# A change to a kernel

A Trainium2 kernel in Tile for eight cores. Each change is traced through the code before it is run; then its result is given, and at the end why.

## The inputs

From the reference program:

~~~python
kernel_name = 'mk_adj_preln_d1_adj_r2_890202'
_drawn_inputs = setup_float32
def setup_float32(seed: int=0):
    np.random.seed(seed)
    _w = jnp.asarray
    def _rec_inputs():
        import jax
        import jax.numpy as jnp
        _gk = jax.random.key(0)
        x = -0.0005207 + 1.001 * jax.random.normal(jax.random.fold_in(_gk, 1), (8192, 128), jnp.float32)
        _a = jax.random.bernoulli(jax.random.fold_in(_gk, 2), 0.000976562, (8192, 8192))
        _a = jnp.logical_or(_a, jnp.swapaxes(_a, -1, -2))
        _a = jnp.logical_or(_a, jnp.eye(8192, dtype=bool))
        _af = _a.astype(jnp.float32)
        _af = _af * jax.random.uniform(jax.random.fold_in(_gk, 3), (8192, 8192), jnp.float32, 0.05, 1)
        adj = _af
        return (x, adj)
    x, adj = _rec_inputs()
    def _L0_gnn_setup():
        import jax, jax.numpy as jnp
        import numpy as np
        N = 8192
        IN_DIM = 128
        OUT_DIM = 128
        def _message(X, A, W):
            deg = jnp.sum(A, axis=1, keepdims=True)
            A_norm = A / jnp.where(deg > 0, deg, 1.0)
            return A_norm @ X @ W
        key = jax.random.key(0)
        k1, k2, k3, k4 = jax.random.split(key, 4)
        X = jax.random.normal(k1, (N, IN_DIM), dtype=jnp.float32)
        A = jax.random.uniform(k2, (N, N), dtype=jnp.float32)
        W_in = jax.random.normal(k3, (IN_DIM, OUT_DIM), dtype=jnp.float32) / np.sqrt(IN_DIM)
        W_out = jax.random.normal(k4, (IN_DIM, OUT_DIM), dtype=jnp.float32) / np.sqrt(IN_DIM)
        return {'X': X, 'A': A, 'W_in': W_in, 'W_out': W_out}
    _L0_gnn_all = _L0_gnn_setup()
    _L0_gnn_in = {k: v for k, v in _L0_gnn_all.items() if k in ('W_in', 'W_out')}
    del _L0_gnn_all
    return {'x': x, 'adj': adj, 'L0_gnn_W_in': _L0_gnn_in['W_in'], 'L0_gnn_W_out': _L0_gnn_in['W_out']}
def setup_float32(seed=0):
    import zlib
    import numpy as np
    out = dict(_drawn_inputs(seed))
    spreads = {}
    factors = {}
    for name, (base, spread) in spreads.items():
        noise = np.random.default_rng([zlib.crc32(name.encode()), seed]).standard_normal(out[name].shape)
        drawn = base * np.exp(spread * noise) if base else spread * noise
        out[name] = jnp.asarray(drawn.astype(out[name].dtype))
    for name, factor in factors.items():
        out[name] = (out[name] * factor).astype(out[name].dtype)
    return out
def setup_inputs():
    return {k: jnp.asarray(v).astype(jnp.bfloat16) for k, v in setup_float32(0).items()}
~~~

## The kernel

This version passes the check below.

~~~python
import concourse.bass as bass
import concourse.tile as tile
from concourse import mybir
from concourse.masks import make_identity
from concourse.replica_groups import get_cc_xor_peer_info
from contextlib import ExitStack
FP32 = mybir.dt.float32
BF16 = mybir.dt.bfloat16
U32 = mybir.dt.uint32
ALU = mybir.AluOpType
ACTF = mybir.ActivationFunctionType
GROUPS = [list(range(8))]
EPS = 1e-5
W = 130
RING = 6
def input_shard_spec():
    return {}
def kernel(tc, ins, outs):
    nc = tc.nc
    x, adj = ins["x"], ins["adj"]
    w_in, w_out = ins["L0_gnn_W_in"], ins["L0_gnn_W_out"]
    out = outs[0]
    with ExitStack() as es:
        const = es.enter_context(tc.tile_pool(name="const", bufs=1))
        lpool = es.enter_context(tc.tile_pool(name="lpool", bufs=RING))
        tpool = es.enter_context(tc.tile_pool(name="tpool", bufs=2))
        spool = es.enter_context(tc.tile_pool(name="spool", bufs=3))
        zpool = es.enter_context(tc.tile_pool(name="zpool", bufs=2))
        ps = es.enter_context(
            tc.tile_pool(name="ps", bufs=1, space=bass.MemoryType.PSUM)
        )
        xs = const.tile([128, 4, 256], BF16, name="xs")
        xv = x[:, :].rearrange("(g k c q s) d -> c k g q (s d)", g=4, k=4, c=8, s=2)
        def load_x(eng, core, k):
            return eng.dma_start(
                out=xs[:, k, :],
                in_=xv[bass.ds(core, 1), k, :, :, :].rearrange("o g q e -> (o g) q e"),
            )
        av = adj[:, :].rearrange(
            "(a t c r s) (g k j) -> c t k g r s a j", a=4, t=4, c=8, s=2, g=4, k=4
        )
        gran = [(kp, t2) for kp in range(4) for t2 in range(4)]
        lt = {n: lpool.tile([128, 2, 4, 512], BF16, name="lt") for n in gran[0:2]}
        index = nc.sync.alloc_register("core_index")
        for arm in tc.SwitchCoreId([mybir.EngineType.SP, mybir.EngineType.Pool], n=512):
            rank = arm.logical % 8
            for k, eng in ((0, nc.sync), (1, nc.gpsimd)):
                eng.dma_start(out=xs[:, k, :], in_=xv[rank, k, :, :, :])
            for kp, t2 in gran[0:2]:
                for s in range(2):
                    for g in range(4):
                        nc.sync.dma_start(
                            out=lt[kp, t2][32 * g : 32 * g + 32, s, :, :],
                            in_=av[rank, t2, kp, g, :, s, :, :],
                        )
            nc.sync.dma_start(out=xs[:, 2, :], in_=xv[rank, 2, :, :, :])
            nc.sync.reg_mov(index, rank)
        pid = nc.sync.snap(index, min_val=0, max_val=7)
        wi = const.tile([128, 128], BF16, name="wi")
        wo = const.tile([128, 128], BF16, name="wo")
        epst = const.tile([128, 1], FP32, name="epst")
        nc.gpsimd.memset(epst[:], EPS)
        warm = const.tile([128, 1], FP32, name="warm")
        nc.scalar.activation(warm[:], epst[:], ACTF.Sqrt)
        def load(kp, t2):
            t = lpool.tile([128, 2, 4, 512], BF16, name="lt")
            lt[kp, t2] = t
            for g in range(4):
                nc.sync.dma_start(
                    out=t[32 * g : 32 * g + 32, :, :, :],
                    in_=av[bass.ds(pid, 1), t2, kp, g, :, :, :, :].rearrange(
                        "o r s a j -> (o r) s a j"
                    ),
                )
        idle = const.tile([128, 512], BF16, name="idle")
        nc.vector.memset(idle[:], 0.0)
        def keep_warm(n):
            pw = ps.tile([128, 512], FP32, name="z3")
            for _ in range(n):
                nc.tensor.matmul(
                    pw[:], lhsT=idle[:, 0:128], rhs=idle[:], start=True, stop=True
                )
        keep_warm(9)
        ident = const.tile([128, 128], BF16, name="ident")
        make_identity(nc, ident[:])
        sel = const.tile([128, 2, 4, 32], BF16, name="sel")
        for a in range(2):
            rows = slice(64 * a, 64 * a + 64)
            nc.gpsimd.tensor_copy(
                sel[rows, :, :, :],
                ident[rows, rows]
                .rearrange("p (j r) -> p j r", j=2)[:, :, None, :]
                .to_broadcast([64, 2, 4, 32]),
            )
        nc.gpsimd.dma_start(out=wi[:], in_=w_in[:, :])
        gall = const.tile([128, 4, 8, 2 * W], BF16, name="gall")
        zrecv = [const.tile([128, 8, 256], BF16, name=f"zrecv{k}") for k in range(4)]
        oall = const.tile([128, 4, 8, 256], BF16, name="oall")
        cs = [const.tile([128, 8, 2, 2], FP32, name=f"cs{n}") for n in range(3)]
        crecv = [
            const.tile([128, 8, 2, 2], FP32, name=f"crecv{n}") for n in range(3)
        ]
        cc = es.enter_context(
            tc.collective(
                replica_groups=GROUPS,
                shared_outs=[gall[:], *[z[:] for z in zrecv], oall[:], *[c[:] for c in crecv]],
                sems=15,
            )
        )
        st = const.tile([128, 8, 6], FP32, name="st")
        mv = const.tile([128, 8, 2], FP32, name="mv")
        rstd = const.tile([128, 8], FP32, name="rstd")
        hh = spool.tile([128, 2, 8, 128], BF16, name="scr")
        hn, hT = hh[:, 0, :, :], hh[:, 1, :, :]
        h4 = const.tile([128, 4, 8, 128], BF16, name="h4")
        gmine = const.tile([128, 4, 2, W], BF16, name="gmine")
        nc.gpsimd.memset(gmine[:, :, :, 128:130], 1.0)
        def stats(kp):
            for t in (2 * kp, 2 * kp + 1):
                d0 = 128 * (t % 2)
                nc.vector.bn_stats(st[:, t, :], xs[:, kp, d0 : d0 + 128])
            for t in (2 * kp, 2 * kp + 1):
                nc.vector.bn_aggr(mv[:, t, :], st[:, t, :])
        def root(t0, t1):
            return nc.scalar.activation(
                rstd[:, t0:t1], mv[:, t0:t1, 1], ACTF.Sqrt, bias=epst[:]
            )
        def recip(t0, t1):
            return nc.vector.reciprocal(rstd[:, t0:t1], rstd[:, t0:t1])
        def scale(kp, eng):
            for t in (2 * kp, 2 * kp + 1):
                d0 = 128 * (t % 2)
                last = eng.tensor_scalar(
                    hn[:, t, :],
                    xs[:, kp, d0 : d0 + 128],
                    mv[:, t, 0:1],
                    rstd[:, t : t + 1],
                    op0=ALU.subtract,
                    op1=ALU.mult,
                )
            return last
        pts, phs, pgs = {}, {}, {}
        def turn(kps, bank):
            pts[kps] = ps.tile([128, 2 * len(kps), 128], BF16, name=bank)
            for n, kp in enumerate(kps):
                for s in range(2):
                    nc.tensor.transpose(
                        pts[kps][:, 2 * n + s, :], hn[:, 2 * kp + s, :], ident[:]
                    )
        def spread(kp, banks):
            for half in range(2):
                phs[kp, half] = ps.tile([128, 2, 256], FP32, name=banks[half])
            for j in range(2):
                for half in range(2):
                    rows = slice(64 * half, 64 * half + 64)
                    nc.tensor.matmul(
                        phs[kp, half][:, j, :],
                        lhsT=sel[rows, j, :, :].rearrange("p g r -> p (g r)"),
                        rhs=hn[rows, 2 * kp : 2 * kp + 2, :].rearrange(
                            "p t d -> p (t d)"
                        ),
                        start=True,
                        stop=True,
                        tile_position=(64 * half, 0),
                    )
        def keep_columns(kps):
            nc.scalar.activation(
                hT[:, 2 * kps[0] : 2 * kps[-1] + 2, :], pts[kps][:], ACTF.Relu
            )
        def keep_rows(kp, a2, on_dve=False):
            dst = h4[:, 2 * a2 : 2 * a2 + 2, 2 * kp : 2 * kp + 2, :].rearrange(
                "p a t d -> p a (t d)"
            )
            if on_dve:
                nc.vector.tensor_scalar(dst, phs[kp, a2][:], 0.0, None, op0=ALU.max)
            else:
                return nc.scalar.activation(dst, phs[kp, a2][:], ACTF.Relu)
        def project(kps, bank):
            pgs[kps] = ps.tile([128, len(kps), 2, 128], FP32, name=bank)
            for n, kp in enumerate(kps):
                for s in range(2):
                    nc.tensor.matmul(
                        pgs[kps][:, n, s, :],
                        lhsT=hT[:, 2 * kp + s, :],
                        rhs=wi[:],
                        start=True,
                        stop=True,
                    )
        def keep_projected(kps):
            nc.scalar.copy(
                gmine[:, kps[0] : kps[-1] + 1, :, 0:128], pgs[kps][:]
            )
        def follow(later, earlier, reason):
            tc.add_manual_dep(
                later.ins,
                earlier.ins.name,
                mybir.DependencyInfo(
                    mybir.DependencyClass.Sync, mybir.DependencyReason.DATA
                ),
                reason=reason,
            )
        def send_g(kp, behind=None):
            inc = cc.remote_dma_broadcast_einops(
                gall[:, kp, :, :],
                gmine[:, kp, :, :].rearrange("p s w -> p (s w)"),
                remote_sem=cc.sems[kp],
                repeat="R p f -> S p R f",
            )
            if behind is not None:
                follow(cc.last_trigger, behind, "the first loads go ahead of the exchange")
            cc.wait_inc(cc.sems[kp], inc, acquire=[gall[:, kp, :, :]])
        zb = {}
        tt = {}
        zs = {}
        yb = [None] * 3
        junk_a = const.tile([128, 1024], BF16, name="junk_a")
        junk_v = [const.tile([128, 512], BF16, name=f"junk_v{i}") for i in range(2)]
        xo = const.tile([128, 8, 128], FP32, name="xo")
        slot_of = {0: (2, 0), 1: (2, 1), 2: (0, 0), 3: (0, 1), 4: (1, 0), 5: (1, 1), 6: (2, 2), 7: (0, 2)}
        def y_of(i):
            bank, slot = slot_of[i]
            return yb[bank][:, slot, :]
        def do_z(kp, t2, ss=(0, 1)):
            if t2 == 0 and ss[0] == 0:
                zb[kp] = [ps.tile([128, 512], FP32, name=f"z{g}") for g in range(4)]
                zs[kp] = zpool.tile([128, 8, 256], BF16, name="zs")
            for s in ss:
                for a in range(4):
                    for g in range(4):
                        nc.tensor.matmul(
                            zb[kp][g][:],
                            lhsT=h4[32 * g : 32 * g + 32, a, 2 * t2 + s, :],
                            rhs=lt[kp, t2][32 * g : 32 * g + 32, s, a, :],
                            start=(t2 == 0 and s == 0 and a == 0),
                            stop=(t2 == 3 and s == 1 and a == 3),
                            tile_position=(32 * g, 0),
                        )
        def evac_z(kp):
            for g in range(4):
                dst = zs[kp][:, :, 64 * g : 64 * g + 64]
                src = zb[kp][g][:].rearrange("p (c j) -> p c j", c=8)
                nc.scalar.copy(dst, src)
        def do_t(kp, t2, bs=(0, 4)):
            if t2 == 0:
                tt[kp] = tpool.tile([128, 8, 1024, 2], BF16, name="tt")
            src = (
                lt[kp, t2][:]
                .rearrange("p s a j -> p (s a j)")
                .bitcast(U32)
                .rearrange("p (a b c) -> p b a c", a=8, b=8)
            )
            dst = (
                tt[kp][:]
                .rearrange("p b i s -> p (b i s)")
                .bitcast(U32)
                .rearrange("p (b t a r) -> p t b a r", b=8, t=4, a=8)
            )
            for b in bs:
                done = nc.vector.transpose(dst[:, t2, b : b + 4, :, :], src[:, b : b + 4, :, :])
            return done
        halved = {}
        def sum_at(kp, b, s, h):
            n, h = (0, kp) if kp < 2 else (kp - 1, h)
            return cs[n][:, b, h, s : s + 1]
        def rows_of(kp, h):
            return (0, 1024) if kp < 2 else (512 * h, 512 * h + 512)
        def halve(kp, bs, h=0):
            i0, i1 = rows_of(kp, h)
            half = (i1 - i0) // 2
            for b in bs:
                f = spool.tile([128, 512, 2], FP32, name="scr")
                nc.gpsimd.tensor_tensor(
                    f[:, 0:half, :],
                    tt[kp][:, b, i0 : i0 + half, :],
                    tt[kp][:, b, i0 + half : i1, :],
                    op=ALU.add,
                )
                halved[kp, b, h] = f[:, 0:half, :]
        def sum_on_act(kp, bs, h=0):
            i0, i1 = rows_of(kp, h)
            for b in bs:
                src = halved.get((kp, b, h), tt[kp][:, b, i0:i1, :])
                n = src.shape[1]
                for s in range(2):
                    junk = junk_a[:, n * (s % (1024 // n)) :][:, 0:n]
                    if (kp, b, h) in halved:
                        junk = src[:, :, s]
                    nc.scalar.activation(
                        junk,
                        src[:, :, s],
                        ACTF.Copy,
                        accum_out=sum_at(kp, b, s, h),
                    )
        def sum_on_dve(kp, bs, h=0):
            i0, i1 = rows_of(kp, h)
            half = (i1 - i0) // 2
            for b in bs:
                for s in range(2):
                    last = nc.vector.scalar_tensor_tensor(
                        junk_v[s][:, 0:half],
                        tt[kp][:, b, i0 : i0 + half, s],
                        1.0,
                        tt[kp][:, b, i0 + half : i1, s],
                        op0=ALU.mult,
                        op1=ALU.add,
                        accum_out=sum_at(kp, b, s, h),
                    )
            return last
        def send_z(kp, behind=None):
            inc = cc.remote_dma_broadcast_einops(
                zrecv[kp][:],
                zs[kp][:],
                remote_sem=cc.sems[4 + kp],
                rearrange="R p S f -> S p R f",
            )
            if behind is not None:
                follow(cc.last_trigger, behind, "the last loads go ahead")
            cc.wait_inc(cc.sems[4 + kp], inc, acquire=[zrecv[kp][:]])
        def send_c(n):
            dst = crecv[n][:].rearrange("p c h s -> p c (h s)")
            inc = cc.remote_dma_broadcast_einops(
                dst,
                cs[n][:].rearrange("p c h s -> p c (h s)"),
                remote_sem=cc.sems[12 + n],
                rearrange="R p S f -> S p R f",
            )
            cc.wait_inc(cc.sems[12 + n], inc, acquire=[dst])
        def do_y(kp, t2, tiles=(0, 1)):
            if yb[0] is None:
                for i in range(3):
                    yb[i] = ps.tile([128, 3, 129], FP32, name=f"y{i}")
            for b0 in (0, 4):
                for i in [2 * t2 + n for n in tiles]:
                    for b in range(b0, b0 + 4):
                        for s in range(2):
                            nc.tensor.matmul(
                                y_of(i),
                                lhsT=tt[kp][:, b, 128 * i : 128 * i + 128, s],
                                rhs=gall[:, kp, b, s * W : s * W + 129],
                                start=(kp == 0 and b == 0 and s == 0 and slot_of[i][1] == 0),
                                stop=(kp == 3 and b == 7 and s == 1),
                                skip_group_check=True,
                            )
        def guarded_reciprocal(dst, deg, in_psum):
            if in_psum:
                for n in range(deg.shape[1]):
                    one = slice(n, n + 1)
                    nc.vector.tensor_scalar(
                        dst[:, one],
                        deg[:, one],
                        0.0,
                        deg[:, one],
                        op0=ALU.is_le,
                        op1=ALU.max,
                    )
            else:
                nc.vector.scalar_tensor_tensor(
                    dst, deg, 0.0, deg, op0=ALU.is_le, op1=ALU.max
                )
            nc.vector.reciprocal(dst, dst)
        rc = const.tile([128, 8], FP32, name="rc")
        rr = const.tile([128, 8], FP32, name="rr")
        cdeg = const.tile([128, 8], FP32, name="cdeg")
        def do_rc(n):
            if n == 0:
                some = slice(0, 4)
                nc.vector.tensor_reduce(
                    cdeg[:, some].rearrange("p (k s) -> p k s", k=2),
                    crecv[n][:].rearrange("p c k s -> p k s c"),
                    axis=mybir.AxisListType.X,
                    op=ALU.add,
                )
            else:
                some = slice(2 * n + 2, 2 * n + 4)
                nc.vector.tensor_reduce(
                    cdeg[:, some],
                    crecv[n][:].rearrange("p c h s -> p s c h"),
                    axis=mybir.AxisListType.XY,
                    op=ALU.add,
                )
            guarded_reciprocal(rc[:, some], cdeg[:, some], False)
        zsum = const.tile([128, 4, 256], BF16, name="zsum")
        partial = {}
        def reduce_z(kp, levels=(0, 1, 2)):
            zr = zrecv[kp]
            if 0 in levels:
                partial[kp] = spool.tile([128, 4, 256], FP32, name="scr")
            f4 = partial[kp]
            if 0 in levels:
                nc.gpsimd.tensor_tensor(f4[:], zr[:, 0:4, :], zr[:, 4:8, :], op=ALU.add)
            if 1 in levels:
                nc.gpsimd.tensor_tensor(
                    f4[:, 0:2, :], f4[:, 0:2, :], f4[:, 2:4, :], op=ALU.add
                )
            if 2 in levels:
                nc.gpsimd.tensor_tensor(
                    zsum[:, kp, :], f4[:, 0, :], f4[:, 1, :], op=ALU.add
                )
        def do_xo(kp):
            if kp % 2 == 0:
                pzs[kp // 2] = ps.tile([128, 4, 128], FP32, name="m")
            pz = pzs[kp // 2]
            for s in range(2):
                nc.tensor.matmul(
                    pz[:, 2 * (kp % 2) + s, :],
                    lhsT=zsum[:, kp, :].rearrange("p (m s) -> p s m", s=2)[:, s, :],
                    rhs=wo[:],
                    start=True,
                    stop=True,
                )
        pzs = {}
        def keep_xo(kp):
            for s in range(2):
                nc.vector.scalar_tensor_tensor(
                    xo[:, 2 * kp + s, :],
                    pzs[kp // 2][:, 2 * (kp % 2) + s, :],
                    rc[:, 2 * kp + s : 2 * kp + s + 1],
                    xs[:, kp, 128 * s : 128 * s + 128],
                    op0=ALU.mult,
                    op1=ALU.add,
                )
        ov = out[:, :].rearrange("(g k c q s) d -> k g q c (s d)", g=4, k=4, c=8, s=2)
        def do_rr(tiles):
            bank, slot = slot_of[tiles[0]]
            guarded_reciprocal(
                rr[:, tiles[0] : tiles[-1] + 1],
                yb[bank][:, slot : slot + len(tiles), 128],
                True,
            )
        def finish_tile(i):
            kp, s = i // 2, i % 2
            nc.vector.scalar_tensor_tensor(
                oall[:, kp, 0, 128 * s : 128 * s + 128],
                y_of(i)[:, 0:128],
                rr[:, i : i + 1],
                xo[:, i, :],
                op0=ALU.mult,
                op1=ALU.add,
            )
        def finish_tiles(kp):
            do_rr((2 * kp, 2 * kp + 1))
            finish_tile(2 * kp)
            finish_tile(2 * kp + 1)
        def finish(kp):
            for arm in tc.SwitchCoreId([mybir.EngineType.Pool], n=512):
                rank = arm.logical % 8
                if rank == 0:
                    arrivals = 0
                    for r in range(1, 8):
                        to = get_cc_xor_peer_info(
                            arm.logical + r, r, node_id_4=arm.node_id_4
                        )
                        arrivals += bin(to.peer_dma_mask).count("1")
                    cc.wait_inc(
                        cc.sems[8 + kp], arrivals, acquire=[oall[:, kp, 1:8, :]]
                    )
                else:
                    to = get_cc_xor_peer_info(
                        arm.logical, rank, node_id_4=arm.node_id_4
                    )
                    cc.remote_dma(
                        oall[:, kp, rank, :],
                        oall[:, kp, 0, :],
                        remote_sem=cc.sems[8 + kp],
                        pid=to.peer_pid,
                        routing_id=to.peer_routing_id,
                        dma_engine_mask=to.peer_dma_mask,
                    )
        def write_out():
            with tc.If(pid == 0):
                for kp in range(4):
                    for g in range(4):
                        nc.sync.dma_start(
                            out=ov[kp, g, :, :, :],
                            in_=oall[32 * g : 32 * g + 32, kp, :, :],
                        )
        es.enter_context(
            tc.manual_schedule(
                engines={
                    mybir.EngineType.PE,
                    mybir.EngineType.DVE,
                    mybir.EngineType.Activation,
                    mybir.EngineType.Pool,
                }
            )
        )
        stats(0)
        root(0, 2)
        stats(1)
        root(2, 4)
        recip(0, 2)
        scale(0, nc.vector)
        recip(2, 4)
        scale(1, nc.vector)
        spread(0, ("y0", "m"))
        keep_rows(0, 0)
        keep_rows(0, 1, True)
        turn((0,), "y1")
        keep_columns((0,))
        keep_warm(3)
        project((0,), "y2")
        keep_projected((0,))
        spread(1, ("y0", "m"))
        turn((1,), "y1")
        send_g(0, keep_rows(1, 0))
        load_x(nc.sync, pid, 3)
        for n in range(2, 16):
            load(*gran[n])
        nc.gpsimd.dma_start(out=wo[:], in_=w_out[:, :])
        keep_rows(1, 1)
        keep_columns((1,))
        do_t(0, 0)
        do_z(0, 0)
        do_t(0, 1, (0,))
        stats(2)
        root(4, 6)
        recip(4, 6)
        scale(2, nc.vector)
        do_t(0, 1, (4,))
        do_z(0, 1)
        project((1,), "y1")
        keep_projected((1,))
        stats(3)
        root(6, 8)
        recip(6, 8)
        scale(3, nc.gpsimd)
        do_y(0, 0)
        spread(2, ("y1", "m"))
        keep_rows(2, 0)
        keep_rows(2, 1)
        do_y(0, 1)
        spread(3, ("y1", "m"))
        keep_rows(3, 0)
        keep_rows(3, 1)
        send_g(1, do_t(0, 2))
        do_z(0, 2)
        turn((2, 3), "m")
        keep_columns((2, 3))
        do_y(0, 2)
        project((2, 3), "m")
        keep_projected((2, 3))
        do_t(0, 3)
        do_z(0, 3)
        halve(0, (5,))
        evac_z(0)
        send_z(0)
        halve(0, (6, 7))
        sum_on_dve(0, (0, 1, 2))
        sum_on_act(0, (3,))
        do_y(0, 3)
        sum_on_act(0, (5, 4, 6, 7))
        reduce_z(0)
        send_g(2, do_t(1, 0))
        do_t(1, 1)
        do_z(1, 0)
        do_z(1, 1)
        do_t(1, 2)
        do_z(1, 2)
        do_y(1, 0)
        send_g(3, do_t(1, 3))
        do_z(1, 3)
        halve(1, (5, 6, 7))
        evac_z(1)
        sum_on_dve(1, (0, 1, 2))
        sum_on_act(1, (3, 5, 4, 6, 7))
        do_y(1, 1)
        do_y(1, 2)
        do_y(1, 3)
        do_t(2, 0)
        do_t(2, 1)
        do_z(2, 0)
        do_z(2, 1)
        send_z(1, sum_on_dve(2, (0, 1)))
        send_c(0)
        reduce_z(1)
        sum_on_act(2, (5, 6, 7))
        do_t(2, 2)
        do_z(2, 2)
        sum_on_dve(2, (2, 3, 4))
        do_t(2, 3)
        sum_on_act(2, (7,), 1)
        do_z(2, 3)
        do_y(2, 0)
        evac_z(2)
        sum_on_dve(2, (0, 1), 1)
        sum_on_act(2, (2, 3, 4, 5, 6), 1)
        do_y(2, 1)
        do_y(2, 2)
        do_xo(0)
        do_xo(1)
        do_t(3, 0)
        send_z(2, do_t(3, 1))
        send_c(1)
        reduce_z(2)
        do_z(3, 0)
        do_z(3, 1)
        sum_on_dve(3, (0,))
        sum_on_act(3, (4, 5, 6, 7))
        do_t(3, 2)
        sum_on_dve(3, (1,))
        do_t(3, 3)
        do_z(3, 2)
        do_rc(0)
        keep_xo(0)
        keep_xo(1)
        do_rc(1)
        sum_on_dve(3, (2, 3))
        halve(3, (4, 5), 1)
        do_z(3, 3)
        evac_z(3)
        send_z(3)
        halve(3, (6,), 1)
        do_y(2, 3, (0,))
        do_y(3, 0)
        sum_on_act(3, (7, 4, 5, 6), 1)
        sum_on_dve(3, (0, 1), 1)
        finish_tiles(0)
        finish(0)
        sum_on_dve(3, (2, 3), 1)
        do_y(3, 1)
        do_xo(2)
        reduce_z(3, (0,))
        send_c(2)
        finish_tiles(1)
        reduce_z(3, (1, 2))
        finish(1)
        keep_xo(2)
        do_y(3, 2)
        finish_tiles(2)
        finish(2)
        do_y(3, 3, (0,))
        do_y(2, 3, (1,))
        do_xo(3)
        do_rc(2)
        do_rr((6,))
        keep_xo(3)
        finish_tile(6)
        do_y(3, 3, (1,))
        do_rr((7,))
        finish_tile(7)
        finish(3)
        write_out()
~~~

## The check

Each version is built for the chip and then run in the instruction-level simulator with its race detector on. The run must end, and the outputs must be finite and agree with the reference within bounds. A version can fail by a data race, a semaphore race, a deadlock, NaN or inf, wrong values, a read of memory that it has not written, or a refusal by the build. The simulator fills memory that was never written with NaN and refuses most reads of bytes that still belong to an earlier tile. Tile gives a tile its slot at its first write; tiles of one tag take their slots in the order in which the code first writes them, while other ready work may be reordered; a deadlock over slots is found when the kernel is built.

## Change 1, to the kernel above

~~~diff
--- before.py
+++ after.py
@@ -31,21 +31,18 @@
         )
         xs = const.tile([128, 4, 256], BF16, name="xs")
         xv = x[:, :].rearrange("(g k c q s) d -> c k g q (s d)", g=4, k=4, c=8, s=2)
-        def load_x(eng, core, k):
-            return eng.dma_start(
-                out=xs[:, k, :],
-                in_=xv[bass.ds(core, 1), k, :, :, :].rearrange("o g q e -> (o g) q e"),
-            )
         av = adj[:, :].rearrange(
             "(a t c r s) (g k j) -> c t k g r s a j", a=4, t=4, c=8, s=2, g=4, k=4
         )
         gran = [(kp, t2) for kp in range(4) for t2 in range(4)]
         lt = {n: lpool.tile([128, 2, 4, 512], BF16, name="lt") for n in gran[0:2]}
+        def load_x(eng, rank, k):
+            eng.dma_start(out=xs[:, k, :], in_=xv[rank, k, :, :, :])
         index = nc.sync.alloc_register("core_index")
         for arm in tc.SwitchCoreId([mybir.EngineType.SP, mybir.EngineType.Pool], n=512):
             rank = arm.logical % 8
-            for k, eng in ((0, nc.sync), (1, nc.gpsimd)):
-                eng.dma_start(out=xs[:, k, :], in_=xv[rank, k, :, :, :])
+            load_x(nc.sync, rank, 0)
+            load_x(nc.gpsimd, rank, 1)
             for kp, t2 in gran[0:2]:
                 for s in range(2):
                     for g in range(4):
@@ -53,7 +50,6 @@
                             out=lt[kp, t2][32 * g : 32 * g + 32, s, :, :],
                             in_=av[rank, t2, kp, g, :, s, :, :],
                         )
-            nc.sync.dma_start(out=xs[:, 2, :], in_=xv[rank, 2, :, :, :])
             nc.sync.reg_mov(index, rank)
         pid = nc.sync.snap(index, min_val=0, max_val=7)
         wi = const.tile([128, 128], BF16, name="wi")
@@ -93,6 +89,9 @@
                 .to_broadcast([64, 2, 4, 32]),
             )
         nc.gpsimd.dma_start(out=wi[:], in_=w_in[:, :])
+        for arm in tc.SwitchCoreId([mybir.EngineType.Pool], n=512):
+            for k in (2, 3):
+                load_x(nc.gpsimd, arm.logical % 8, k)
         gall = const.tile([128, 4, 8, 2 * W], BF16, name="gall")
         zrecv = [const.tile([128, 8, 256], BF16, name=f"zrecv{k}") for k in range(4)]
         oall = const.tile([128, 4, 8, 256], BF16, name="oall")
@@ -503,27 +502,24 @@
         spread(1, ("y0", "m"))
         turn((1,), "y1")
         send_g(0, keep_rows(1, 0))
-        load_x(nc.sync, pid, 3)
         for n in range(2, 16):
             load(*gran[n])
         nc.gpsimd.dma_start(out=wo[:], in_=w_out[:, :])
         keep_rows(1, 1)
         keep_columns((1,))
-        do_t(0, 0)
+        do_t(0, 0, (0,))
+        stats(2)
+        stats(3)
+        root(4, 8)
+        do_t(0, 0, (4,))
+        recip(4, 8)
+        scale(2, nc.vector)
+        scale(3, nc.gpsimd)
+        do_t(0, 1)
         do_z(0, 0)
-        do_t(0, 1, (0,))
-        stats(2)
-        root(4, 6)
-        recip(4, 6)
-        scale(2, nc.vector)
-        do_t(0, 1, (4,))
         do_z(0, 1)
         project((1,), "y1")
         keep_projected((1,))
-        stats(3)
-        root(6, 8)
-        recip(6, 8)
-        scale(3, nc.gpsimd)
         do_y(0, 0)
         spread(2, ("y1", "m"))
         keep_rows(2, 0)
~~~

### Trace

1. Hunks in order, no judgement.
 - Hunk 1: the `load_x` built on `bass.ds(core, 1)` goes. A new `load_x(eng, rank, k)` takes a static rank. It touches `xs[:, k, :]` and `xv`.
 - Hunk 1, arm body: k=0 on SP and k=1 on Pool, through the helper.
 - Hunk 2: the SP load of `xs[:, 2, :]` leaves the first switch.
 - Hunk 3: a second `SwitchCoreId` on Pool only loads k=2 and k=3 after the `wi` load.
 - Hunk 4: `load_x(nc.sync, pid, 3)` goes.
 - Hunk 4, schedule: `do_t(0, 0)` splits into `(0,)` and `(4,)`, and `do_t(0, 1)` becomes whole. `stats(3)`, `root` and `recip` for both, and `scale(3, nc.gpsimd)` move up. Tags: `tt` (tpool, bufs=2), with `st`, `mv`, `rstd`, and `scr` for `hn`.

2. Are the new loads the same bytes? `xv` has dims c, k, g, q, (s d). `xv[rank, k, :, :, :]` is [4, 32, 256] into `xs[:, k, :]`, which is [128, 256]. That is the form already used for k=0 and k=1, the latter from Pool. Both sides are bf16, so there is no cast. For k=2 and 3 every partition of `xs[:, k, :]` gets written once. The rank is `arm.logical % 8`, as in the first switch.

3. Does anything still call the old helper? The only call with `pid` was the removed one. `pid` remains defined by `snap(index, ...)`, and `load` and `write_out` use it. The inner parameter `rank` shadows nothing that matters.

4. Who writes `xs[:, 2]` and `xs[:, 3]` before `stats(2)` and `stats(3)`? The Pool switch stands in program order ahead of the schedule, so Tile records write-then-read and orders DVE behind the DMA. The later readers (`scale`, `keep_xo`) come after too.

5. Moved statistics. `stats(2)` fills `mv[:, 4:6]` and `stats(3)` fills `mv[:, 6:8]`. `root(4, 8)` reads `mv[:, 4:8, 1]`, shape [128, 4], and writes `rstd[:, 4:8]`. `recip(4, 8)` inverts those four in place. `scale(2)` uses t=4,5 and `scale(3)` uses t=6,7. All are written under those names before use. The operands are SBUF fp32 and bf16, legal on ACT, DVE and Pool.

6. Can the engine orders lock? ACT: `keep_rows(1,1)`, `keep_columns((1,))`, `root(4,8)`, then `keep_projected((1,))`. DVE: transposes b 0–3, stats 2 and 3, transposes b 4–7, `recip`, `scale(2)`, `do_t(0,1)`. `recip` needs `root`, which needs the stats placed earlier on DVE. Pool still meets `send_g(0)`, the `wo` load, `scale(3)`, then `send_g(1, ...)`. Its `scale(3)` needs `recip`, `mv` and `xs`. No cycle appears in the printed order.

7. PSUM. The y1 order is still `turn((1,))`, `project((1,))`, `spread(2)`, `spread(3)`. The z and m orders are unmoved. `spread(2)` reads `hn` t=4,5 after `scale(2)`, and `turn((2, 3))` comes after `scale(3)`. This place closes.

8. The split of `do_t(0, 0)`. Is the function safe to call twice with t2=0? Its head is
 `if t2 == 0: tt[kp] = tpool.tile([128, 8, 1024, 2], BF16, name="tt")`.
 There is no test on `bs`, unlike `do_z`, which has `if t2 == 0 and ss[0] == 0`. The split in the earlier version was on t2=1, which skips the branch.

9. Run by hand.
 - `do_t(0, 0, (0,))`: `tt[0]` = tile A. `dst[:, 0, 0:4, :, :]` is written, that is A's b 0–3 at t=0.
 - `do_t(0, 0, (4,))`: t2 is 0 again, so `tt[0]` = tile B. B's b 4–7 at t=0 is written.
 - `do_t(0, 1)`: bs (0, 4), B's b 0–7 at t=1. `do_t(0, 2)` and `do_t(0, 3)` fill t=2 and t=3 of B.
 Nothing afterwards names A, and nothing writes B's b 0–3 at t=0.

10. Which bytes are those? Per partition the U32 view is (b t a r) with b=8, t=4, a=8, leaving r=32. Each U32 holds the two s values, so one t covers 8·32 = 256 values of i. The hole in B is b 0–3, i 0–255, both s: 4·256·2·2 = 4096 bytes per partition out of 32768.

11. Who reads the hole first? `do_y(0, 0)` comes next on PE among readers of `tt[0]`: t2=0, b0=0, i=0, b=0, s=0 gives `lhsT=tt[kp][:, b, 128 * i : 128 * i + 128, s]`, which is B's b=0, i 0–127. That lies wholly in the hole. `sum_on_dve(0, (0, 1, 2))` and `sum_on_act(0, (3,))` read it too.

12. Could B land on A's slot, so that the old values happen to serve? `tpool` has bufs=2, and A has only its transpose as an accessor, so its release can come early. If B takes the other slot, the hole was never written and holds the NaN fill. If B takes A's slot, the hole's bytes still belong to the earlier tile A, and the simulator refuses that read. Either placement makes the read invalid.

13. Does the extra tile block allocation? A has no later reader, so it can be released once its transpose is done. B, tt[1], tt[2] and tt[3] then rotate through two slots as before. No slot deadlock follows.

14. Weighing. The new Pool loads and the moved statistics close by program order. The duplicated allocation is certain on every schedule, and one consequence is the first matmul of `do_y(0, 0)` reading unwritten bytes of B. NaN in `y_of(0)` would only follow from that read where the fill is what it finds. The forecast is a failure by a read of memory that was never written in the tile.

Verdict before the run: it reads memory that it has not written, or goes out of bounds (chance of passing: 3 in 100).

### Result

The version read memory that it had not written, or went out of bounds.

~~~text
concourse.bass_interp.WorkerFailure: Worker process crashed during simulation: 1 (exit code 1), 2 (exit code 1), 3 (exit code 1), 4 (exit code 1), 5 (exit code 1), 6 (exit code 1), 7 (exit code 1), 8 (exit code 1)
Worker 1 raised RuntimeError: Attempt to read data for sbuf tensor tt_11062 (id: 57) accessed memory that's partially uninitialized
(The other workers' errors are in this exception's `raised`, and on stderr.)
~~~

## Trying a fix

Step 9 found it: with t2 == 0 in both halves of the split, `tt[0]` is allocated twice, and b 0–3 of the second tile stay unwritten at t=0. The message's `tt_11062` is a tile of that name, "partially uninitialized". The guard needs a test on `bs`, as `do_z` tests `ss`; this keeps the split.

~~~diff
--- before.py
+++ after.py
@@ -241,5 +241,5 @@
                 nc.scalar.copy(dst, src)
         def do_t(kp, t2, bs=(0, 4)):
-            if t2 == 0:
+            if t2 == 0 and bs[0] == 0:
                 tt[kp] = tpool.tile([128, 8, 1024, 2], BF16, name="tt")
             src = (
~~~

Both halves of `do_t(0, 0)` now write one tile, so each of its eight b blocks is filled at all four t before `do_y(0, 0)` and the sums read them. The calls with the default `bs` still allocate once per kp. No space or count changes. What remains is a second fault hidden by the early stop, in the second Pool switch or the moved statistics; both follow forms already used, so the risk is modest. Chance of passing: 88 in 100.

The patched version passed the check.

The pass confirms that one tile now serves both halves of `do_t(0, 0)`; the patched version was not run on a chip. The patch cures the fault and gives up nothing of the change, whose other hunks no run tested alone. The forecast's "filled at all four t before `do_y(0, 0)`" is false: `do_t(0, 2)` and `do_t(0, 3)` come after it, and `do_y(0, 0)` reads i 0–255, the t=0 part.

## Why change 1 failed

A helper that allocates under a condition must meet that condition once per tile. Before the change the bare `if t2 == 0:` was enough, since t2=0 was always transposed in one call and only t2=1 was split.

The fault could show on a chip as well: the matmuls and sums would use whatever those SBUF bytes held, giving wrong outputs unless the fresh tile took the first tile's slot with its data still there (not run).

The trace in hindsight. The forecast was right. Steps 8 and 9 decided it, and they hold; so does step 10's 4096 bytes out of 32768.

Step 12 left open which slot the second tile takes. Step 11's first reader, `do_y(0, 0)`, does not fit "partially uninitialized", since its first read lies wholly in the hole; the sums, which read written bytes too, do. The first run stopped at this fault, but the patched version passes the check with the moved loads, statistics and engine orders of steps 2 to 7 unchanged.

To carry over. When a call to a helper that allocates its tile under a condition is split into several calls, check that the condition is true for only the first of them, and that the later calls write into that same tile.
